# Three-layer compressed interaction network on gathered embeddings, followed by an MLP

A Trainium2 kernel in raw Bass, and a series of changes to it. Each change is traced through the code, then its result is given.

The batch is cut into 16 tiles of four blocks. Pool gathers 39 embedding fields per tile into `emb`, ScalarE spreads them into `emb_rep`, PE transposes one block at a time into `x_rep`, and SP builds shifted and replicated copies through `x_scratch`. VectorE multiplies pairs into the rings of `prod` and into `stage`, while ScalarE and Pool split some products into high and low float32r parts for PE, which accumulates the three layers alternately in the two banks of `acc`. The steps are skewed, with layer 0 one block ahead, layer 2 one block behind, and the first and last steps peeled from the hardware loops. Counting semaphores order everything, many of their wait values coming from `slots_before` and `group_index`; a three-layer MLP then runs over the reduced sums.

## The inputs

The reference program's inputs, by name, type and shape:

~~~text
dense_ctx: float32 [2048, 16]
ids: int32 [2048, 39]
tbl_0: float32 [125000, 16]
tbl_1: float32 [125000, 16]
tbl_2: float32 [125000, 16]
tbl_3: float32 [125000, 16]
tbl_4: float32 [1250, 16]
tbl_5: float32 [125000, 16]
tbl_6: float32 [1250, 16]
tbl_7: float32 [1000, 16]
tbl_8: float32 [1000, 16]
tbl_9: float32 [12500, 16]
tbl_10: float32 [125000, 16]
tbl_11: float32 [12500, 16]
tbl_12: float32 [1000, 16]
tbl_13: float32 [1250, 16]
tbl_14: float32 [1000, 16]
tbl_15: float32 [125000, 16]
tbl_16: float32 [1000, 16]
tbl_17: float32 [1250, 16]
tbl_18: float32 [12500, 16]
tbl_19: float32 [1250, 16]
tbl_20: float32 [1250, 16]
tbl_21: float32 [125000, 16]
tbl_22: float32 [12500, 16]
tbl_23: float32 [1000, 16]
tbl_24: float32 [125000, 16]
tbl_25: float32 [125000, 16]
tbl_26: float32 [12500, 16]
tbl_27: float32 [1250, 16]
tbl_28: float32 [1250, 16]
tbl_29: float32 [1000, 16]
tbl_30: float32 [125000, 16]
tbl_31: float32 [1000, 16]
tbl_32: float32 [1250, 16]
tbl_33: float32 [125000, 16]
tbl_34: float32 [1000, 16]
tbl_35: float32 [1000, 16]
tbl_36: float32 [1250, 16]
tbl_37: float32 [125000, 16]
tbl_38: float32 [1250, 16]
W_top1: float32 [272, 512]
b_top1: float32 [512]
W_top2: float32 [512, 256]
b_top2: float32 [256]
W_top3: float32 [256, 1]
L0_rec_W0: float32 [1521, 128]
L0_rec_W1: float32 [2496, 128]
L0_rec_W2: float32 [2496, 128]
L0_rec_b0: float32 [128]
L0_rec_b1: float32 [128]
L0_rec_b2: float32 [128]
~~~

## The kernel

This version passes the check below.

~~~python
from contextlib import ExitStack
from functools import partial
import numpy as np
import concourse.bass as bass
from concourse import mybir
F32 = mybir.dt.float32
F32R = mybir.dt.float32r
I32 = mybir.dt.int32
ALU = mybir.AluOpType
ACT = mybir.ActivationFunctionType
AX = mybir.AxisListType
P = 128
BATCH = 2048
FIELDS = 39
DIM = 16
TILES = BATCH // P
DB = 4
BPT = DIM // DB
BLOCKS = TILES * BPT
COLS = DB * P
LAYER = 128
HIDDEN = LAYER // 2
DELTAS = 3
OFFSETS = FIELDS // 2 + 1
K0 = -(-OFFSETS // DELTAS)
ROWS0 = FIELDS * DELTAS
FQ = 4
GB = 32
KF = -(-FIELDS // FQ)
NG = HIDDEN // GB
XROWS = FIELDS + K0 * DELTAS - 1
PAIR = 2
SG = KF // PAIR
KINDS = ("F" * -(-K0 // PAIR), "PNDPDPPNPN", "PNDPDPPNNN")
SLOTS = tuple(len(k) for k in KINDS)
WHOLE_W = [(layer, i) for layer in (1, 2) for i in range(SLOTS[layer]) if KINDS[layer][i] == "N"]
SPLIT_W = [(layer, i) for layer in (1, 2) for i in range(SLOTS[layer]) if KINDS[layer][i] != "N"]
N_RING = 4
RAW_RING = 2
P_RING = 4
D_RING = 4
GATHERS = (11, 10, 10, 8)
SCR = 4
XC = 2
READ0_AFTER, READ1_AFTER = (7,9,9), (7,9,9)
READ_X_AFTER = 5
SUM01_AFTER = 5
FIRST_AFTER = (5, 6, 8, 9)
assert all(KINDS[1][i] != "D" for i in (*READ0_AFTER, READ_X_AFTER, SUM01_AFTER))
assert all(KINDS[2][i] != "D" for i in (*READ1_AFTER, *FIRST_AFTER))
DENSE = 16
H1, H2 = 512, 256
M1, M2 = H1 // P, H2 // P
CHUNKS = BATCH // COLS
assert SLOTS[1] == SLOTS[2] == NG * SG and KF % PAIR == 0 and BPT == 4 and SCR == BPT
assert sum(GATHERS) == FIELDS
def slots_before(kinds, layer, m, i=0):
    s1, s2 = (sum(k in kinds for k in KINDS[n]) for n in (1, 2))
    within = sum(k in kinds for k in KINDS[layer][:i])
    peeled = isinstance(m, int)
    last = s1 + (s1 + s2) * (BLOCKS - 2)
    if layer == 1:
        if peeled and m in (0, BLOCKS - 1):
            return (0 if m == 0 else last) + within
        return m * (s1 + s2) + (within - s2)
    if peeled and m >= BLOCKS - 2:
        return last + s1 + (m - (BLOCKS - 2)) * s2 + within
    return m * (s1 + s2) + (2 * s1 + within)
for _kinds, _ring, _size in (("N", N_RING, 1), ("P", RAW_RING, 1), ("P", P_RING, 1), ("D", D_RING, PAIR)):
    assert BPT * _size * sum(k in _kinds for ks in KINDS[1:] for k in ks) % _ring == 0
def vector_order(layer):
    tiles = [(i, k) for i in range(SLOTS[layer]) if KINDS[layer][i] == "D" for k in range(PAIR)]
    order, open_tile = [], None
    for i in range(SLOTS[layer]):
        if KINDS[layer][i] == "D":
            continue
        order.append(("slot", i))
        if open_tile:
            order.append(("rest", *open_tile))
            open_tile = None
        if tiles and tiles[0][0] <= i + 1:
            open_tile = tiles.pop(0)
            order.append(("mult", *open_tile))
    if open_tile:
        order.append(("rest", *open_tile))
    assert not tiles and order[-1] == ("slot", SLOTS[layer] - 1)
    return order
def group_index(layer, m):
    peeled = isinstance(m, int)
    if layer == 0:
        return m if peeled and m < 2 else m * 3 - 3
    if layer == 1:
        if peeled and m == 0:
            return 2
        return 3 * m if peeled and m == BLOCKS - 1 else m * 3 + 1
    if peeled and m >= BLOCKS - 2:
        return 3 * (BLOCKS - 1) + 1 + (m - (BLOCKS - 2))
    return m * 3 + 5
def build(nc, ids, tables, dense_t, w0a, w0b, w_whole, w_split, b_cin, wt1, bt1, wt2, bt2, wt3, y):
    with ExitStack() as ctx:
        def sb(name, shape, dt=F32):
            return ctx.enter_context(nc.sbuf_tensor(name, shape, dt))
        def ps(name, shape):
            return ctx.enter_context(nc.psum_tensor(name, shape, F32))
        def sem(name):
            return ctx.enter_context(nc.semaphore(name))
        x_scratch = nc.dram_tensor("x_scratch", (SCR, XROWS, COLS), F32)
        z_scratch = nc.dram_tensor("z_scratch", (2, P, BATCH), F32)
        ids_tile = sb("ids_tile", [P, FIELDS], I32)
        emb = sb("emb", [P, FIELDS * DIM])
        emb_rep = sb("emb_rep", [P, DIM, ROWS0])
        ident = sb("ident", [P, P])
        x_t = sb("x_t", [ROWS0, COLS])
        x_shift = sb("x_shift", [P, K0, COLS])
        x_copy = sb("x_copy", [P, XC, KF, COLS])
        prod = sb("prod", [P, SLOTS[0] + N_RING + RAW_RING, PAIR, COLS])
        p_hi = sb("p_hi", [P, P_RING, PAIR, COLS], F32R)
        p_lo = sb("p_lo", [P, P_RING, PAIR, COLS], F32R)
        d_hi = sb("d_hi", [P, D_RING, COLS], F32R)
        d_lo = sb("d_lo", [P, D_RING, COLS], F32R)
        w0_sb = sb("w0_sb", [ROWS0, K0, LAYER])
        w_sb = sb("w_sb", [P, len(WHOLE_W), PAIR, LAYER])
        w_hi = sb("w_hi", [P, len(SPLIT_W), PAIR, LAYER], F32R)
        w_lo = sb("w_lo", [P, len(SPLIT_W), PAIR, LAYER], F32R)
        w_staged = x_copy[:, 1, :, :].rearrange("p k c -> p (k c)")[:, 0:len(SPLIT_W) * PAIR * LAYER]
        b_sb = sb("b_sb", [P, 3])
        direct01 = sb("direct01", [P, 2, COLS])
        direct2 = sb("direct2", [P, COLS])
        part01 = sb("part01", [P, BPT, P])
        part2 = sb("part2", [P, BPT, P])
        z01 = sb("z01", [P, P])
        z2 = sb("z2", [P, P])
        bt1_sb = sb("bt1_sb", [P, M1])
        bt2_sb = sb("bt2_sb", [P, M2])
        wt3_sb = sb("wt3_sb", [P, M2])
        z_all = x_copy[:, 0, 0:2 * CHUNKS, :].rearrange("p (k c) n -> p k c n", k=2)
        h1 = x_copy[:, 1, 0:2 * M1, :].rearrange("p (a m) n -> p a m n", a=2)
        h2 = prod[:, 0:2, :, :]
        y_sb = prod[0:1, 2:4, :, :].rearrange("p a b n -> p (a b) n")
        shift_flat = x_shift[:, :, :].rearrange("p k n -> p (k n)")
        wt1_z = shift_flat[:, 0:2 * H1].rearrange("p (k n) -> p k n", k=2)
        wt1_d = shift_flat[0:DENSE, 2 * H1:3 * H1]
        dense_sb = shift_flat[0:DENSE, 3 * H1:3 * H1 + BATCH]
        wt2_sb = emb_rep[:, :, :].rearrange("p d f -> p (d f)")[:, 0:M1 * H2].rearrange("p (k n) -> p k n", k=M1)
        x_rep = ps("x_rep", [ROWS0, COLS])
        hid = [ps(f"hid{layer}", [P, NG, COLS]) for layer in (1, 2)]
        acc = ps("acc", [P, 2, COLS])
        stage = ps("stage", [P, COLS])
        ids_loaded = sem("ids_loaded")
        w_loaded = sem("w_loaded")
        mlp_w_loaded = sem("mlp_w_loaded")
        w0_summed = sem("w0_summed")
        w_rounded = sem("w_rounded")
        w_parted = sem("w_parted")
        ident_zeroed = sem("ident_zeroed")
        ident_ready = sem("ident_ready")
        gathers_begun = sem("gathers_begun")
        gathered = sem("gathered")
        emb_copied = sem("emb_copied")
        transposed = sem("transposed")
        x_t_ready = sem("x_t_ready")
        scratch_written = sem("scratch_written")
        shift_loaded = sem("shift_loaded")
        copy_loaded = [sem(f"copy_loaded{i}") for i in range(SG)]
        first_ready = sem("first_ready")
        first_used = sem("first_used")
        prod_ready = sem("prod_ready")
        whole_used = sem("whole_used")
        hi_ready = sem("hi_ready")
        lo_ready = sem("lo_ready")
        split_used = sem("split_used")
        tile_staged = sem("tile_staged")
        tile_hi = sem("tile_hi")
        tile_lo = sem("tile_lo")
        tile_used = sem("tile_used")
        group_read = sem("group_read")
        hidden_ready = [sem(f"hidden_ready{layer}") for layer in (1, 2)]
        reduced = sem("reduced")
        parts01 = sem("parts01")
        parts2 = sem("parts2")
        z01_ready = sem("z01_ready")
        z2_ready = sem("z2_ready")
        z_written = sem("z_written")
        z_loaded = sem("z_loaded")
        last_z_loaded = sem("last_z_loaded")
        mlp1_done = sem("mlp1_done")
        mlp2_done = sem("mlp2_done")
        mlp3_done = sem("mlp3_done")
        h1_ready = sem("h1_ready")
        h2_ready = sem("h2_ready")
        y_ready = sem("y_ready")
        y_written = sem("y_written")
        block = ctx.enter_context(nc.Block())
        def prod_at(layer, r, i):
            if layer == 0:
                return i
            if KINDS[layer][i] == "N":
                return SLOTS[0] + slots_before("N", layer, r, i) % N_RING
            return SLOTS[0] + N_RING + slots_before("P", layer, r, i) % RAW_RING
        def wait_multiplied(eng, layer, m, slot):
            if layer == 0:
                eng.wait_ge(first_ready, m * SLOTS[0] + (slot + 1))
            elif KINDS[layer][slot] == "D":
                eng.wait_ge(tile_staged, slots_before("D", layer, m, slot + 1) * PAIR)
            else:
                eng.wait_ge(prod_ready, slots_before("NP", layer, m, slot + 1))
        def wait_contracted(eng, layer, m, slot):
            kind = KINDS[layer][slot]
            if kind == "F":
                eng.wait_ge(first_used, m * SLOTS[0] + (slot + 1))
                return
            before = slots_before(kind, layer, m, slot + 1)
            if kind == "D":
                eng.wait_ge(tile_used, before * PAIR)
            else:
                eng.wait_ge(split_used if kind == "P" else whole_used, before)
        def steps(eng, body):
            for r in range(BPT):
                body(r, r)
            with eng.Fori(1, TILES - 1) as t:
                for j in range(BPT):
                    body(t * BPT + j, 2 * BPT + j)
            for r in range(BLOCKS - BPT, BLOCKS):
                body(r, r)
        @block.sync
        def _(sp):
            def load_ids(t):
                if isinstance(t, int):
                    first = t * FIELDS
                else:
                    first = sp.snap(t * FIELDS)
                if not (isinstance(t, int) and t == 0):
                    sp.wait_ge(gathered, t * (16 * FIELDS))
                sp.dma_start(ids_tile[:, :], ids[:, bass.ds(first, FIELDS)]).then_inc(ids_loaded, 16)
            load_ids(0)
            sp.dma_start(w0_sb[:, :, :], w0a).then_inc(w_loaded, 16)
            sp.dma_start(prod[0:ROWS0, 0:2, :, :].rearrange("p a b c -> p (a b c)")[:, 0:K0 * LAYER],
                         w0b).then_inc(w_loaded, 16)
            sp.dma_start(b_sb[:, :], b_cin).then_inc(w_loaded, 16)
            sp.dma_start(w_staged, w_split).then_inc(w_loaded, 16)
            sp.dma_start(w_sb[:, :, :, :].rearrange("p a b c -> p (a b c)"), w_whole).then_inc(w_loaded, 16)
            sp.dma_start(bt1_sb[:, :], bt1).then_inc(mlp_w_loaded, 16)
            sp.dma_start(bt2_sb[:, :], bt2).then_inc(mlp_w_loaded, 16)
            sp.dma_start(wt3_sb[:, :], wt3).then_inc(mlp_w_loaded, 16)
            def load_shift(m, r):
                slot = r % SCR
                sp.wait_ge(x_t_ready, m + 1)
                sp.dma_start(x_scratch.ap()[slot, 0:FIELDS, :],
                             x_t[0:ROWS0:DELTAS, :]).then_inc(scratch_written, 16)
                sp.dma_start(x_scratch.ap()[slot, FIELDS:XROWS, :],
                             x_t[0:(XROWS - FIELDS) * DELTAS:DELTAS, :]).then_inc(scratch_written, 16)
                sp.wait_ge(scratch_written, m * 32 + 32)
                if r >= 1:
                    wait_multiplied(sp, 0, m - 1, SLOTS[0] - 1)
                for k in range(K0):
                    src = bass.AP(tensor=x_scratch, offset=(slot * XROWS + k * DELTAS) * COLS,
                                  ap=[[COLS, FIELDS], [COLS, DELTAS], [1, COLS]])
                    sp.dma_start(x_shift[0:ROWS0, k, :], src).then_inc(shift_loaded, 16)
            def load_copies(m, r):
                if r == 1:
                    sp.wait_ge(w_parted, 1)
                for i in range(SG):
                    if r == 1:
                        wait_multiplied(sp, 1, 0, i)
                    if r >= XC:
                        wait_multiplied(sp, 2, m - XC, SLOTS[2] - SG + i)
                    for q in range(FQ):
                        src = bass.AP(tensor=x_scratch, offset=((r % SCR) * XROWS + i * PAIR * FQ + q) * COLS,
                                      ap=[[0, GB], [FQ * COLS, PAIR], [1, COLS]])
                        sp.dma_start(x_copy[q * GB:(q + 1) * GB, r % XC, i * PAIR:(i + 1) * PAIR, :],
                                     src).then_inc(copy_loaded[i], 16)
            def write_z(t):
                first = t * P if isinstance(t, int) else sp.snap(t * P)
                sp.wait_ge(z01_ready, t + 1)
                sp.wait_ge(z2_ready, t + 1)
                for k, z in enumerate((z01, z2)):
                    sp.dma_start(z_scratch.ap()[k, :, bass.ds(first, P)], z[:, :]).then_inc(z_written, 16)
            load_ids(1)
            load_shift(0, 0)
            load_shift(1, 1)
            load_copies(0, 0)
            def step(n, r, t):
                if r % BPT == 2 and r < BLOCKS - 2 * BPT:
                    load_ids(t + 2)
                if r < BLOCKS - 2:
                    load_shift(n + 2, r + 2)
                if r < BLOCKS - 1:
                    load_copies(n + 1, r + 1)
                if r >= BPT and r % BPT == 2:
                    write_z(t - 1)
            for r in range(BPT):
                step(r, r, 0)
            with sp.Fori(1, TILES - 2) as t:
                for j in range(BPT):
                    step(t * BPT + j, 2 * BPT + j, t)
            for r in range(BLOCKS - 2 * BPT, BLOCKS):
                step(r, r, r // BPT)
            wait_multiplied(sp, 0, BLOCKS - 1, SLOTS[0] - 1)
            sp.wait_ge(transposed, BLOCKS)
            sp.dma_start(wt1_z, wt1[0:2 * P, :].rearrange("(k p) n -> p k n", p=P)).then_inc(mlp_w_loaded, 16)
            sp.dma_start(wt1_d, wt1[2 * P:2 * P + DENSE, :]).then_inc(mlp_w_loaded, 16)
            sp.dma_start(wt2_sb, wt2.rearrange("(k p) n -> p k n", p=P)).then_inc(mlp_w_loaded, 16)
            sp.dma_start(dense_sb, dense_t).then_inc(mlp_w_loaded, 16)
            for i in range(SLOTS[2]):
                wait_multiplied(sp, 2, BLOCKS - 2, i)
            sp.wait_ge(z_written, 32 * (TILES - 1))
            done = (CHUNKS - 1) * COLS
            for k in range(2):
                sp.dma_start(z_all[:, k, 0:CHUNKS - 1, :], z_scratch.ap()[k, :, 0:done]).then_inc(z_loaded, 16)
            write_z(TILES - 1)
            sp.wait_ge(z_written, 32 * TILES)
            for k in range(2):
                sp.dma_start(z_all[:, k, CHUNKS - 1, :], z_scratch.ap()[k, :, done:BATCH]).then_inc(last_z_loaded, 16)
            sp.wait_ge(scratch_written, 32 * BLOCKS)
        @block.gpsimd
        def _(pool):
            nc.gpsimd.memset(ident[:, :], 0.0).then_inc(ident_zeroed, 1)
            def begin_gathers(t):
                pool.wait_ge(ids_loaded, (t + 1) * 16)
                if not (isinstance(t, int) and t == 0):
                    pool.wait_ge(emb_copied, t)
                pool.sem_inc(gathers_begun, 1)
            def gather(f):
                nc.gpsimd.indirect_dma_start(
                    out=emb[:, f * DIM:(f + 1) * DIM], out_offset=None, in_=tables[f],
                    in_offset=bass.IndirectOffsetOnAxis(ap=ids_tile[:, f:f + 1], axis=0),
                ).then_inc(gathered, 16)
            def part_slot(layer, m, r, i):
                pos = prod_at(layer, r, i)
                at = slots_before("P", layer, r, i) % P_RING
                pool.wait_ge(hi_ready, slots_before("P", layer, m, i + 1))
                nc.gpsimd.tensor_tensor(p_lo[:, at, :, :], prod[:, pos, :, :],
                                        p_hi[:, at, :, :].bitcast(F32), ALU.subtract).then_inc(lo_ready, 1)
            p_slots = [[i for i in range(SLOTS[layer]) if KINDS[layer][i] == "P"] for layer in range(3)]
            def step(n, r, t):
                if r < 2:
                    todo = [f for f in range(FIELDS) if f % 2 == r]
                elif r < BLOCKS - BPT - 2:
                    f = sum(GATHERS[:(r - 2) % BPT])
                    todo = list(range(f, f + GATHERS[(r - 2) % BPT]))
                else:
                    todo = []
                work = [(1, n, r, i) for i in p_slots[1]]
                if r >= 1:
                    work += [(2, n - 1, r - 1, i) for i in p_slots[2]]
                for i, w in enumerate(work):
                    part_slot(*w)
                    if i == 1 and todo and r % BPT == 2:
                        begin_gathers(t + 2)
                    if i >= 2 and todo:
                        gather(todo.pop(0))
                for f in todo:
                    gather(f)
            begin_gathers(0)
            for f in range(FIELDS):
                gather(f)
            pool.wait_ge(ident_zeroed, 1)
            nc.gpsimd.affine_select(out=ident[:, :], in_=ident[:, :], compare_op=ALU.not_equal, fill=1.0,
                                    base=0, pattern=[[-1, P]], channel_multiplier=1).then_inc(ident_ready, 1)
            begin_gathers(1)
            for r in range(BPT):
                step(r, r, 0)
            with pool.Fori(1, TILES - 2) as t:
                for j in range(BPT):
                    step(t * BPT + j, 2 * BPT + j, t)
            for r in range(BLOCKS - 2 * BPT, BLOCKS):
                step(r, r, r // BPT)
            for i in p_slots[2]:
                part_slot(2, BLOCKS - 1, BLOCKS - 1, i)
        @block.scalar
        def _(act):
            def copy_emb(t):
                act.wait_ge(gathered, (t + 1) * (16 * FIELDS))
                if not (isinstance(t, int) and t == 0):
                    act.wait_ge(transposed, t * BPT)
                src = emb[:, :].rearrange("p (f d) -> p d f", d=DIM).unsqueeze(3).to_broadcast([P, DIM, FIELDS, DELTAS])
                dst = emb_rep[:, :, :].rearrange("p d (f j) -> p d f j", j=DELTAS)
                nc.scalar.activation(dst, src, ACT.Copy).then_inc(emb_copied, 1)
            def read_x(m, r):
                act.wait_ge(transposed, m + 1)
                if r >= 1:
                    act.wait_ge(scratch_written, m * 32)
                nc.scalar.activation(x_t[:, :], x_rep[:, :], ACT.Copy).then_inc(x_t_ready, 1)
            def read_hidden(layer, m, r, g):
                wait_contracted(act, layer, m, SLOTS[layer] - 1)
                if r >= 1:
                    for i in range(g * SG, (g + 1) * SG):
                        if i == (g + 1) * SG - 1 or KINDS[layer + 1][i + 1:(g + 1) * SG].count("D") == 0 and KINDS[layer + 1][i] == "D":
                            wait_multiplied(act, layer + 1, m - 1, i)
                for q in range(FQ):
                    last = nc.scalar.activation(
                        hid[layer][q * GB:(q + 1) * GB, g, :],
                        acc[g * GB:(g + 1) * GB, group_index(layer, r) % 2, :], ACT.Relu,
                        bias=b_sb[g * GB:(g + 1) * GB, layer:layer + 1])
                last.then_inc(hidden_ready[layer], 1)
            def read_direct(layer, m, r):
                wait_contracted(act, layer, m, SLOTS[layer] - 1)
                bank = acc[:, group_index(layer, r) % 2, :]
                if layer < 2:
                    if layer == 0 and r >= 2:
                        act.wait_ge(reduced, m - 1)
                    nc.scalar.activation(direct01[layer * HIDDEN:(layer + 1) * HIDDEN, r % 2, :],
                                         bank[HIDDEN:LAYER, :], ACT.Relu,
                                         bias=b_sb[HIDDEN:LAYER, layer:layer + 1]).then_inc(group_read, 1)
                else:
                    if r >= 1:
                        act.wait_ge(parts2, m)
                    nc.scalar.activation(direct2[:, :], bank, ACT.Relu,
                                         bias=b_sb[:, layer:layer + 1]).then_inc(group_read, 1)
            def round_slot(layer, m, r, i):
                pos = prod_at(layer, r, i)
                index = slots_before("P", layer, r, i)
                act.wait_ge(prod_ready, slots_before("NP", layer, m, i + 1))
                if index >= P_RING:
                    act.wait_ge(split_used, slots_before("P", layer, m, i) + (1 - P_RING))
                nc.scalar.activation(p_hi[:, index % P_RING, :, :], prod[:, pos, :, :], ACT.Copy).then_inc(hi_ready, 1)
            def round_tile(layer, m, r, i, k):
                index = slots_before("D", layer, r, i) * PAIR + k
                act.wait_ge(tile_staged, slots_before("D", layer, m, i) * PAIR + (k + 1))
                if index >= D_RING:
                    act.wait_ge(tile_used, slots_before("D", layer, m, i) * PAIR + (k + 1 - D_RING))
                nc.scalar.activation(d_hi[:, index % D_RING, :], stage[:, :], ACT.Copy).then_inc(tile_hi, 1)
            def round_layer(layer, m, r, between):
                for what, i, *k in vector_order(layer):
                    if what == "slot" and KINDS[layer][i] == "P":
                        round_slot(layer, m, r, i)
                    if what == "mult":
                        round_tile(layer, m, r, i, *k)
                    for after, read in between:
                        if what == "slot" and i == after:
                            read()
            act.wait_ge(w_loaded, 16 * 5)
            nc.scalar.activation(w_hi[:, :, :, :].rearrange("p a b c -> p (a b c)"), w_staged,
                                 ACT.Copy).then_inc(w_rounded, 1)
            copy_emb(0)
            read_x(0, 0)
            read_x(1, 1)
            read_hidden(0, 0, 0, 0)
            read_hidden(0, 0, 0, 1)
            read_direct(0, 0, 0)
            def step(n, r, t):
                def read_last_layer():
                    if r >= 2:
                        read_direct(2, n - 2, r - 2)
                def read_first_layer(part):
                    if r < BLOCKS - 1:
                        if part < NG:
                            read_hidden(0, n + 1, r + 1, part)
                        else:
                            read_direct(0, n + 1, r + 1)
                def read_next_x():
                    if r < BLOCKS - 2:
                        read_x(n + 2, r + 2)
                def read_middle_layer(part):
                    if part < NG:
                        read_hidden(1, n, r, part)
                    else:
                        read_direct(1, n, r)
                if r % BPT == 2 and r < BLOCKS - BPT:
                    copy_emb(t + 1)
                round_layer(1, n, r, [(3, read_last_layer), (READ_X_AFTER, read_next_x)]
                            + [(i, partial(read_first_layer, part)) for part, i in enumerate(READ0_AFTER)])
                middle = [(i, partial(read_middle_layer, part)) for part, i in enumerate(READ1_AFTER)]
                if r >= 1:
                    round_layer(2, n - 1, r - 1, middle)
                else:
                    for _, read in middle:
                        read()
            for r in range(BPT):
                step(r, r, 0)
            with act.Fori(1, TILES - 1) as t:
                for j in range(BPT):
                    step(t * BPT + j, 2 * BPT + j, t)
            for r in range(BLOCKS - BPT, BLOCKS):
                step(r, r, TILES - 1)
            round_layer(2, BLOCKS - 1, BLOCKS - 1,
                        [(1, lambda: read_direct(2, BLOCKS - 2, BLOCKS - 2))])
            read_direct(2, BLOCKS - 1, BLOCKS - 1)
            act.wait_ge(mlp_w_loaded, 16 * 7)
            def read_h1(c):
                for i in range(0, M1, 2):
                    act.wait_ge(mlp1_done, M1 * c + i + 1)
                    if c >= 2:
                        act.wait_ge(mlp2_done, M2 * (c - 1))
                    nc.scalar.activation(h1[:, c % 2, i, :], hid[i // NG][:, i % NG, :], ACT.Relu,
                                         bias=bt1_sb[:, i:i + 1]).then_inc(h1_ready, 1)
            def read_h2(c):
                act.wait_ge(mlp2_done, M2 * c + 1)
                if c >= 2:
                    act.wait_ge(mlp3_done, c - 1)
                nc.scalar.activation(h2[:, c % 2, 0, :], acc[:, 0, :], ACT.Relu,
                                     bias=bt2_sb[:, 0:1]).then_inc(h2_ready, 1)
            def write_y(c):
                act.wait_ge(mlp3_done, c + 1)
                nc.scalar.activation(y_sb[:, c, :], stage[0:1, :], ACT.Copy).then_inc(y_ready, 1)
                act.wait_ge(y_ready, c + 1)
                act.dma_start(y[:, c * COLS:(c + 1) * COLS], y_sb[:, c, :]).then_inc(y_written, 16)
            read_h1(0)
            for c in range(CHUNKS):
                if c + 1 < CHUNKS:
                    read_h1(c + 1)
                read_h2(c)
                if c >= 1:
                    write_y(c - 1)
            write_y(CHUNKS - 1)
            act.wait_ge(y_written, 16 * CHUNKS)
        @block.vector
        def _(dve):
            dve.wait_ge(w_loaded, 16 * 5)
            nc.vector.tensor_tensor(
                w0_sb[:, :, :], w0_sb[:, :, :],
                prod[0:ROWS0, 0:2, :, :].rearrange("p a b c -> p (a b c)")[:, 0:K0 * LAYER]
                .rearrange("p (k s) -> p k s", k=K0), ALU.add).then_inc(w0_summed, 1)
            dve.wait_ge(w_rounded, 1)
            nc.vector.tensor_tensor(
                w_lo[:, :, :, :].rearrange("p a b c -> p (a b c)"), w_staged,
                w_hi[:, :, :, :].rearrange("p a b c -> p (a b c)").bitcast(F32),
                ALU.subtract).then_inc(w_parted, 1)
            dve.wait_ge(w0_summed, 1)
            def free_slot(layer, m, r, i):
                kind = KINDS[layer][i]
                ring = N_RING if kind == "N" else RAW_RING
                if slots_before(kind, layer, r, i) >= ring:
                    dve.wait_ge(whole_used if kind == "N" else lo_ready,
                                slots_before(kind, layer, m, i) + (1 - ring))
                return prod_at(layer, r, i)
            def products0(m, r, i):
                if i == 0:
                    dve.wait_ge(shift_loaded, (m + 1) * (16 * K0))
                    dve.wait_ge(transposed, m + 1)
                if r >= 1:
                    dve.wait_ge(first_used, m * SLOTS[0] + (i + 1 - SLOTS[0]))
                k, n = i * PAIR, min(PAIR, K0 - i * PAIR)
                nc.vector.tensor_tensor(
                    prod[0:ROWS0, i, 0:n, :],
                    x_rep[:, :].unsqueeze(1).to_broadcast([ROWS0, n, COLS]),
                    x_shift[0:ROWS0, k:k + n, :], ALU.mult).then_inc(first_ready, 1)
            def products(layer, m, r, between):
                for n, (what, i, *tile) in enumerate(vector_order(layer)):
                    g, pair = divmod(i, SG)
                    index = slots_before("D", layer, r, i) * PAIR + sum(tile)
                    count = slots_before("D", layer, m, i) * PAIR + sum(tile)
                    if what != "rest":
                        if g == 0 and not sum(tile):
                            dve.wait_ge(copy_loaded[pair], (m + 1) * (16 * FQ))
                        if n == 0 or i == SG:
                            dve.wait_ge(hidden_ready[layer - 1], m * NG + (g + 1))
                    left = hid[layer - 1][:, g, :]
                    if what == "slot":
                        slot = free_slot(layer, m, r, i)
                        nc.vector.tensor_tensor(
                            prod[:, slot, :, :], left.unsqueeze(1).to_broadcast([P, PAIR, COLS]),
                            x_copy[:, r % XC, pair * PAIR:(pair + 1) * PAIR, :], ALU.mult).then_inc(prod_ready, 1)
                    if what == "mult":
                        if index >= 1:
                            dve.wait_ge(tile_lo, count)
                        nc.vector.tensor_tensor(stage[:, :], left, x_copy[:, r % XC, pair * PAIR + tile[0], :],
                                                ALU.mult).then_inc(tile_staged, 1)
                    if what == "rest":
                        dve.wait_ge(tile_hi, count + 1)
                        nc.vector.tensor_tensor(d_lo[:, index % D_RING, :], stage[:, :],
                                                d_hi[:, index % D_RING, :].bitcast(F32),
                                                ALU.subtract).then_inc(tile_lo, 1)
                    for after, work in between:
                        if what == "slot" and i == after:
                            work()
            def sum_block(direct, part, slot):
                return nc.vector.tensor_reduce(
                    part[:, slot, :], direct.rearrange("p (d b) -> p b d", d=DB), AX.X, ALU.add)
            def sum_tile(part, z):
                return nc.vector.tensor_reduce(z[:, :], part[:, :, :].rearrange("p j b -> p b j"), AX.X, ALU.add)
            def sum01(m, r, t):
                dve.wait_ge(group_read, group_index(1, m) + 1)
                if r >= BPT and r % BPT == 0:
                    dve.wait_ge(z01_ready, t)
                sum_block(direct01[:, r % 2, :], part01, r % BPT).then_inc(reduced, 1)
                if r % BPT == BPT - 1:
                    dve.wait_ge(reduced, m + 1)
                    if r >= BPT:
                        dve.wait_ge(z_written, t * 32)
                    sum_tile(part01, z01).then_inc(z01_ready, 1)
            def sum2(m, r, t):
                dve.wait_ge(group_read, group_index(2, m) + 1)
                if r >= BPT and r % BPT == 0:
                    dve.wait_ge(z2_ready, t)
                sum_block(direct2[:, :], part2, r % BPT).then_inc(parts2, 1)
                if r % BPT == BPT - 1:
                    dve.wait_ge(parts2, m + 1)
                    if r >= BPT:
                        dve.wait_ge(z_written, t * 32)
                    sum_tile(part2, z2).then_inc(z2_ready, 1)
            for m in range(2):
                for i in range(SLOTS[0]):
                    products0(m, m, i)
            def step(n, r, t):
                sums = []
                if r >= 1:
                    sums = [(SUM01_AFTER, partial(sum01, n - 1, r - 1, t if r % BPT >= 1 else t - 1))]
                products(1, n, r, sums)
                if r >= 2:
                    sum2(n - 2, r - 2, t if r % BPT >= 2 else t - 1)
                firsts = []
                if r < BLOCKS - 2:
                    firsts = [(after, partial(products0, n + 2, r + 2, i)) for i, after in enumerate(FIRST_AFTER)]
                if r >= 1:
                    products(2, n - 1, r - 1, firsts)
                else:
                    for _, first in firsts:
                        first()
            for r in range(BPT):
                step(r, r, 0)
            with dve.Fori(1, TILES - 1) as t:
                for j in range(BPT):
                    step(t * BPT + j, 2 * BPT + j, t)
            for r in range(BLOCKS - BPT, BLOCKS):
                step(r, r, TILES - 1)
            products(2, BLOCKS - 1, BLOCKS - 1, [])
            sum2(BLOCKS - 2, BLOCKS - 2, TILES - 1)
            sum01(BLOCKS - 1, BLOCKS - 1, TILES - 1)
            sum2(BLOCKS - 1, BLOCKS - 1, TILES - 1)
            dve.wait_ge(mlp_w_loaded, 16 * 7)
            def bias_relu(out, bank, bias):
                return nc.vector.tensor_scalar(out, bank, bias, 0.0, ALU.add, ALU.max)
            def read_h1(c):
                for i in range(1, M1, 2):
                    dve.wait_ge(mlp1_done, M1 * c + i + 1)
                    if c >= 2:
                        dve.wait_ge(mlp2_done, M2 * (c - 1))
                    bias_relu(h1[:, c % 2, i, :], hid[i // NG][:, i % NG, :],
                              bt1_sb[:, i:i + 1]).then_inc(h1_ready, 1)
            read_h1(0)
            for c in range(CHUNKS):
                if c + 1 < CHUNKS:
                    read_h1(c + 1)
                dve.wait_ge(mlp2_done, M2 * (c + 1))
                if c >= 2:
                    dve.wait_ge(mlp3_done, c - 1)
                bias_relu(h2[:, c % 2, 1, :], acc[:, 1, :], bt2_sb[:, 1:2]).then_inc(h2_ready, 1)
        @block.tensor
        def _(pe):
            def transpose_block(m, r, t):
                pe.wait_ge(emb_copied, t + 1)
                if r >= 1:
                    wait_multiplied(pe, 0, m - 1, SLOTS[0] - 1)
                    pe.wait_ge(x_t_ready, m)
                for d in range(DB):
                    last = nc.tensor.transpose(x_rep[:, d * P:(d + 1) * P], emb_rep[:, (r % BPT) * DB + d, :],
                                               ident[:, :])
                last.then_inc(transposed, 1)
            def contract(layer, m, r):
                bank = acc[:, group_index(layer, r) % 2, :]
                if group_index(layer, r) >= 2:
                    pe.wait_ge(group_read, group_index(layer, m) - 1)
                def product(w, rhs, first=False, last=False):
                    return nc.tensor.matmul(bank, w, rhs, start=first, stop=last)
                order = [item for item in vector_order(layer) if item[0] != "mult"]
                for n, (_, i, *tile) in enumerate(order):
                    kind = KINDS[layer][i]
                    start, stop = n == 0, n == len(order) - 1
                    if kind in "FN":
                        wait_multiplied(pe, layer, m, i)
                        slot = prod_at(layer, r, i)
                        tiles = min(PAIR, K0 - i * PAIR) if layer == 0 else PAIR
                        for k in range(tiles):
                            if layer == 0:
                                w, rhs = w0_sb[:, i * PAIR + k, :], prod[0:ROWS0, slot, k, :]
                            else:
                                w, rhs = w_sb[:, WHOLE_W.index((layer, i)), k, :], prod[:, slot, k, :]
                            last = product(w, rhs, start and k == 0, stop and k == tiles - 1)
                        last.then_inc(whole_used if kind == "N" else first_used, 1)
                    if kind == "P":
                        e = SPLIT_W.index((layer, i))
                        at = slots_before("P", layer, r, i) % P_RING
                        pe.wait_ge(hi_ready, slots_before("P", layer, m, i + 1))
                        for k in range(PAIR):
                            product(w_hi[:, e, k, :], p_hi[:, at, k, :], start and k == 0)
                            product(w_lo[:, e, k, :], p_hi[:, at, k, :])
                        pe.wait_ge(lo_ready, slots_before("P", layer, m, i + 1))
                        for k in range(PAIR):
                            last = product(w_hi[:, e, k, :], p_lo[:, at, k, :], False, stop and k == PAIR - 1)
                        last.then_inc(split_used, 1)
                    if kind == "D":
                        e, k = SPLIT_W.index((layer, i)), tile[0]
                        at = (slots_before("D", layer, r, i) * PAIR + k) % D_RING
                        pe.wait_ge(tile_lo, slots_before("D", layer, m, i) * PAIR + (k + 1))
                        product(w_hi[:, e, k, :], d_hi[:, at, :], start)
                        product(w_lo[:, e, k, :], d_hi[:, at, :])
                        product(w_hi[:, e, k, :], d_lo[:, at, :], False, stop).then_inc(tile_used, 1)
            def mlp1(c):
                pe.wait_ge(z_loaded if c < CHUNKS - 1 else last_z_loaded, 32)
                for i in range(M1):
                    bank, cols = hid[i // NG][:, i % NG, :], slice(i * P, (i + 1) * P)
                    if c >= 1:
                        pe.wait_ge(h1_ready, M1 * c)
                    nc.tensor.matmul(bank, wt1_z[:, 0, cols], z_all[:, 0, c, :], start=True, stop=False)
                    nc.tensor.matmul(bank, wt1_z[:, 1, cols], z_all[:, 1, c, :], start=False, stop=False)
                    nc.tensor.matmul(bank, wt1_d[:, cols], dense_sb[:, c * COLS:(c + 1) * COLS],
                                     start=False, stop=True).then_inc(mlp1_done, 1)
            def mlp2(c):
                pe.wait_ge(h1_ready, M1 * (c + 1))
                if c >= 1:
                    pe.wait_ge(h2_ready, M2 * c)
                for i in range(M2):
                    for k in range(M1):
                        last = nc.tensor.matmul(acc[:, i, :], wt2_sb[:, k, i * P:(i + 1) * P], h1[:, c % 2, k, :],
                                                start=(k == 0), stop=(k == M1 - 1))
                    last.then_inc(mlp2_done, 1)
            def mlp3(c):
                pe.wait_ge(h2_ready, M2 * (c + 1))
                if c >= 1:
                    pe.wait_ge(y_ready, c)
                for k in range(M2):
                    last = nc.tensor.matmul(stage[0:1, :], wt3_sb[:, k:k + 1], h2[:, c % 2, k, :],
                                            start=(k == 0), stop=(k == M2 - 1))
                last.then_inc(mlp3_done, 1)
            pe.wait_ge(ident_ready, 1)
            transpose_block(0, 0, 0)
            transpose_block(1, 1, 0)
            pe.wait_ge(w0_summed, 1)
            contract(0, 0, 0)
            pe.wait_ge(w_parted, 1)
            def step(n, r, t):
                if r < BLOCKS - 2:
                    transpose_block(n + 2, r + 2, t if r % BPT < 2 else t + 1)
                if r < BLOCKS - 1:
                    contract(0, n + 1, r + 1)
                contract(1, n, r)
                if r >= 1:
                    contract(2, n - 1, r - 1)
            for r in range(BPT):
                step(r, r, 0)
            with pe.Fori(1, TILES - 1) as t:
                for j in range(BPT):
                    step(t * BPT + j, 2 * BPT + j, t)
            for r in range(BLOCKS - BPT, BLOCKS):
                step(r, r, TILES - 1)
            contract(2, BLOCKS - 1, BLOCKS - 1)
            pe.wait_ge(mlp_w_loaded, 16 * 7)
            pe.wait_ge(group_read, 3 * BLOCKS)
            mlp1(0)
            for c in range(CHUNKS):
                if c + 1 < CHUNKS:
                    mlp1(c + 1)
                mlp2(c)
                if c >= 1:
                    mlp3(c - 1)
            mlp3(CHUNKS - 1)
def kernel(**inputs):
    import concourse.bacc as bacc
    from concourse.bass_utils import run_bass_kernel_spmd
    nc = bacc.Bacc("TRN2", target_bir_lowering=False, num_devices=1)
    arrays = {}
    def given(name, a):
        a = np.ascontiguousarray(a)
        arrays[name] = a
        return nc.dram_tensor(name, a.shape, mybir.dt.from_np(a.dtype), kind="ExternalInput").ap()
    def arr(name):
        return np.asarray(inputs[name])
    ids = given("ids_in", arr("ids").reshape(TILES, P, FIELDS).transpose(1, 0, 2).reshape(P, TILES * FIELDS))
    tables = [given(f"tbl_{f}_in", arr(f"tbl_{f}")) for f in range(FIELDS)]
    dense_t = given("dense_t_in", arr("dense_ctx").T)
    w = arr("L0_rec_W0").reshape(FIELDS, FIELDS, LAYER)
    pairs = [np.zeros((FIELDS, DELTAS, K0, LAYER), w.dtype) for _ in range(2)]
    fields = np.arange(FIELDS)
    for k in range(K0):
        for j in range(DELTAS):
            delta = k * DELTAS + j
            if delta < OFFSETS:
                pairs[0][:, j, k] = w[fields, (fields + delta) % FIELDS]
                if delta > 0:
                    pairs[1][:, j, k] = w[(fields + delta) % FIELDS, fields]
    w0a = given("w0a_in", pairs[0].reshape(ROWS0, K0, LAYER))
    w0b = given("w0b_in", pairs[1].reshape(ROWS0, K0 * LAYER))
    def by_tile(w):
        full = np.zeros((KF * FQ, HIDDEN, LAYER), w.dtype)
        full[:FIELDS] = w.reshape(FIELDS, HIDDEN, LAYER)
        return full.reshape(KF, FQ, NG, GB, LAYER).transpose(1, 3, 2, 0, 4).reshape(P, NG * SG, PAIR * LAYER)
    w12 = np.stack([by_tile(arr("L0_rec_W1")), by_tile(arr("L0_rec_W2"))], axis=1)
    w_whole, w_split = (given(name, np.stack([w12[:, layer - 1, i] for layer, i in which], axis=1).reshape(P, -1))
                        for name, which in (("w_whole_in", WHOLE_W), ("w_split_in", SPLIT_W)))
    b_cin = given("b_cin_in", np.stack([arr(f"L0_rec_b{i}") for i in range(3)], axis=1))
    wt1 = given("wt1_in", arr("W_top1"))
    bt1 = given("bt1_in", arr("b_top1").reshape(M1, P).T)
    wt2 = given("wt2_in", arr("W_top2"))
    bt2 = given("bt2_in", arr("b_top2").reshape(M2, P).T)
    wt3 = given("wt3_in", arr("W_top3").reshape(M2, P).T)
    y = nc.dram_tensor("y_out", (1, BATCH), F32, kind="ExternalOutput").ap()
    build(nc, ids, tables, dense_t, w0a, w0b, w_whole, w_split, b_cin, wt1, bt1, wt2, bt2, wt3, y)
    result = run_bass_kernel_spmd(nc, [arrays], core_ids=[0])
    return result.results[0]["y_out"].reshape(BATCH, 1)
~~~

## The check

Each version is built for the chip and then run in the instruction-level simulator with its race detector on. The run must end, and the outputs must be finite and agree with the reference within bounds. A version can fail by a data race (a PSUM bank conflict among them), a semaphore race, a deadlock, NaN or inf, wrong values, a read of memory that it has not written, or a refusal by the build. The simulator fills memory that was never written with NaN and refuses most reads of bytes that still belong to an earlier tile.

## Change 1, to the kernel above

~~~diff
--- before.py
+++ after.py
@@ -39,15 +39,18 @@
 RAW_RING = 2
 P_RING = 4
 D_RING = 4
-GATHERS = (11, 10, 10, 8)
+GATHERS = (12, 12, 11, 4)
+FIRST_GATHERS = 31
 SCR = 4
 XC = 2
-READ0_AFTER, READ1_AFTER = (7,9,9), (7,9,9)
+READ0_AFTER, READ1_AFTER = (7, 9, 9), (7, 9, 9)
+READ2_AFTER = 3
 READ_X_AFTER = 5
+EMB_AFTER = 5
 SUM01_AFTER = 5
 FIRST_AFTER = (5, 6, 8, 9)
-assert all(KINDS[1][i] != "D" for i in (*READ0_AFTER, READ_X_AFTER, SUM01_AFTER))
-assert all(KINDS[2][i] != "D" for i in (*READ1_AFTER, *FIRST_AFTER))
+assert all(KINDS[1][i] != "D" for i in (*READ0_AFTER, READ2_AFTER, READ_X_AFTER, SUM01_AFTER))
+assert all(KINDS[2][i] != "D" for i in (*READ1_AFTER, READ2_AFTER, EMB_AFTER, *FIRST_AFTER))
 DENSE = 16
 H1, H2 = 512, 256
 M1, M2 = H1 // P, H2 // P
@@ -334,7 +337,7 @@
             p_slots = [[i for i in range(SLOTS[layer]) if KINDS[layer][i] == "P"] for layer in range(3)]
             def step(n, r, t):
                 if r < 2:
-                    todo = [f for f in range(FIELDS) if f % 2 == r]
+                    todo = list(range(FIRST_GATHERS + r, FIELDS, 2))
                 elif r < BLOCKS - BPT - 2:
                     f = sum(GATHERS[:(r - 2) % BPT])
                     todo = list(range(f, f + GATHERS[(r - 2) % BPT]))
@@ -358,6 +361,8 @@
             nc.gpsimd.affine_select(out=ident[:, :], in_=ident[:, :], compare_op=ALU.not_equal, fill=1.0,
                                     base=0, pattern=[[-1, P]], channel_multiplier=1).then_inc(ident_ready, 1)
             begin_gathers(1)
+            for f in range(FIRST_GATHERS):
+                gather(f)
             for r in range(BPT):
                 step(r, r, 0)
             with pool.Fori(1, TILES - 2) as t:
@@ -384,9 +389,10 @@
             def read_hidden(layer, m, r, g):
                 wait_contracted(act, layer, m, SLOTS[layer] - 1)
                 if r >= 1:
-                    for i in range(g * SG, (g + 1) * SG):
-                        if i == (g + 1) * SG - 1 or KINDS[layer + 1][i + 1:(g + 1) * SG].count("D") == 0 and KINDS[layer + 1][i] == "D":
-                            wait_multiplied(act, layer + 1, m - 1, i)
+                    slots = range(g * SG, (g + 1) * SG)
+                    last_d = [i for i in slots if KINDS[layer + 1][i] == "D"][-1:]
+                    for i in sorted({slots[-1], *last_d}):
+                        wait_multiplied(act, layer + 1, m - 1, i)
                 for q in range(FQ):
                     last = nc.scalar.activation(
                         hid[layer][q * GB:(q + 1) * GB, g, :],
@@ -456,11 +462,11 @@
                         read_hidden(1, n, r, part)
                     else:
                         read_direct(1, n, r)
-                if r % BPT == 2 and r < BLOCKS - BPT:
-                    copy_emb(t + 1)
-                round_layer(1, n, r, [(3, read_last_layer), (READ_X_AFTER, read_next_x)]
+                round_layer(1, n, r, [(READ2_AFTER, read_last_layer), (READ_X_AFTER, read_next_x)]
                             + [(i, partial(read_first_layer, part)) for part, i in enumerate(READ0_AFTER)])
                 middle = [(i, partial(read_middle_layer, part)) for part, i in enumerate(READ1_AFTER)]
+                if r % BPT == 1 and r < BLOCKS - BPT:
+                    middle.insert(0, (EMB_AFTER, partial(copy_emb, t + 1)))
                 if r >= 1:
                     round_layer(2, n - 1, r - 1, middle)
                 else:
@@ -474,7 +480,7 @@
             for r in range(BLOCKS - BPT, BLOCKS):
                 step(r, r, TILES - 1)
             round_layer(2, BLOCKS - 1, BLOCKS - 1,
-                        [(1, lambda: read_direct(2, BLOCKS - 2, BLOCKS - 2))])
+                        [(READ2_AFTER, lambda: read_direct(2, BLOCKS - 2, BLOCKS - 2))])
             read_direct(2, BLOCKS - 1, BLOCKS - 1)
             act.wait_ge(mlp_w_loaded, 16 * 7)
             def read_h1(c):
~~~

This gathers 31 fields of tile 1 before the steps, redistributes later gathers, moves `copy_emb` one step earlier into layer 2's rounding, and names the read positions. Two things are to be checked: whether Pool can issue every gather `copy_emb` awaits without a `hi_ready` that ScalarE raises only afterwards, and whether the `transposed` count it awaits covers the last read of `emb_rep`.

`copy_emb(t + 1)` runs after layer 2's slot 5 in step 4t + 1 and awaits `gathered` at (t + 2) * 624. Pool issues that tile's fields as 12, 12, 11 and 4 over steps 4t - 2 to 4t + 1; tile 1 gets 31 before the steps, then 4 and 4. In step 4t + 1, `work` holds layer 1's five "P" slots and then layer 2's slots 0, 3, 5 and 6, and the four gathers follow items 2 to 5. Item 5 is layer 2's slot 0, whose `hi_ready` ScalarE raises before slot 5. All 39 gathers are therefore issued without any increment that follows the copy.

The copy awaits `transposed` 4t + 4. PE transposes block 4t + 3, the tile's last, at the head of step 4t + 1, with the increment on the fourth transpose; the Trainium skill's page "TensorE: Matmul & The Clock Gate" states that matmuls complete in program order. ScalarE already awaited that count in `read_x` after layer 1's slot 5. `transpose_block` for block 4t + 4 awaits `emb_copied` t + 2, so every read of `emb_rep` is ordered.

Verdict: it passes the check.

Result: the version passed the check.

## Change 2, on top of change 1

~~~diff
--- before.py
+++ after.py
@@ -337,7 +337,7 @@
             p_slots = [[i for i in range(SLOTS[layer]) if KINDS[layer][i] == "P"] for layer in range(3)]
             def step(n, r, t):
                 if r < 2:
-                    todo = list(range(FIRST_GATHERS + r, FIELDS, 2))
+                    todo = [f for f in range(FIELDS) if f % 2 == r]
                 elif r < BLOCKS - BPT - 2:
                     f = sum(GATHERS[:(r - 2) % BPT])
                     todo = list(range(f, f + GATHERS[(r - 2) % BPT]))
@@ -361,8 +361,6 @@
             nc.gpsimd.affine_select(out=ident[:, :], in_=ident[:, :], compare_op=ALU.not_equal, fill=1.0,
                                     base=0, pattern=[[-1, P]], channel_multiplier=1).then_inc(ident_ready, 1)
             begin_gathers(1)
-            for f in range(FIRST_GATHERS):
-                gather(f)
             for r in range(BPT):
                 step(r, r, 0)
             with pool.Fori(1, TILES - 2) as t:
~~~

This drops the early batch of tile 1's gathers and issues its fields during steps 0 and 1 instead, even fields first, then odd. Two things are to be checked: whether `begin_gathers(1)` still precedes one gather of every field, and whether Pool issues all the gathers `copy_emb(1)` awaits before any `part_slot` whose `hi_ready` ScalarE raises after that copy.

`begin_gathers(1)` still stands directly ahead of `step(0, 0, 0)`. Step 0 takes the 20 even fields and step 1 the 19 odd ones, so each of the 39 is gathered once, after `emb_copied` 1. That place holds.

`copy_emb(1)` runs in step 1 after layer 2's slot 5 and awaits `gathered` 2 * 624 = 1248. Step 0 issues its 20 gathers without touching layer 2. In step 1 `work` has nine items: layer 1's five "P" slots, then layer 2's slots 0, 3, 5 and 6. One gather follows each item from index 2, so six are out after slot 5, and `gathered` stands at 624 + 26 * 16 = 1040. Thirteen gathers remain, all behind the `part_slot` of slot 6.

That `part_slot` awaits `hi_ready` 2 * 5 + 4 = 14. ScalarE has raised 5 + 5 + 3 = 13; the fourteenth is `round_slot` for slot 6, which follows the copy. ScalarE waits for Pool's gathers and Pool for ScalarE's rounding. VectorE also halts, at the "rest" of tile (4, 0), because that tile's `tile_hi` comes after the copy too. The circle is closed.

Verdict: it deadlocks.

Result: the version deadlocked.

~~~text
DeadlockException: Deadlock detected!
simulate(): machine quiescent with 49 timeline(s) still parked — deadlock:
  core 0 I-1048: parked on SemWait { wait: SyncWait { sync_type: semaphore, id: 124, ant_name: Some("hi_ready"), wait_mode: sem_ge_imm, wait_value: Some(14), wait_reg: None }, receive_overhead_ns: 35 }
  core 0 I-1050: parked on DeviceAcquire { device: Engine { engine: Pool, component: WAIT_STAGE }, role: OTHER, parts: DeviceParts { mask: 65535, mode: 0 } }
  core 0 I-167: parked on SemWait { wait: SyncWait { sync_type: semaphore, id: 122, ant_name: Some("prod_ready"), wait_mode: sem_ge_imm, wait_value: Some(22), wait_reg: None }, receive_overhead_ns: 0 }
[cut]
~~~

## Change 3, on top of change 1

~~~diff
--- before.py
+++ after.py
@@ -31,11 +31,11 @@
 XROWS = FIELDS + K0 * DELTAS - 1
 PAIR = 2
 SG = KF // PAIR
-KINDS = ("F" * -(-K0 // PAIR), "PNDPDPPNPN", "PNDPDPPNNN")
+KINDS = ("N" * -(-K0 // PAIR), "PNDPDPPNPN", "PNDPDPPNPN")
 SLOTS = tuple(len(k) for k in KINDS)
 WHOLE_W = [(layer, i) for layer in (1, 2) for i in range(SLOTS[layer]) if KINDS[layer][i] == "N"]
 SPLIT_W = [(layer, i) for layer in (1, 2) for i in range(SLOTS[layer]) if KINDS[layer][i] != "N"]
-N_RING = 4
+N_RING = 8
 RAW_RING = 2
 P_RING = 4
 D_RING = 4
~~~

This marks layer 0's slots "N" instead of "F", turns layer 2's slot 8 from "N" to "P", and doubles `N_RING` to 8. Two things are to be checked: whether the enlarged `prod` fits in an SBUF partition beside the other buffers, and whether `contract` for layer 0 still raises `first_used`, on which `products0` waits.

`prod` has `SLOTS[0] + N_RING + RAW_RING` = 14 slots of 4,096 bytes, so it takes 57,344 bytes per partition, 16,384 more than with a ring of 4. Ahead of `w_lo`, in `sb` order, also stand `x_copy` 40,960, `p_hi` and `p_lo` 32,768, `d_hi` and `d_lo` 16,384, `x_shift` 14,336, `w_hi` 14,336, `w_sb` 6,144, `w0_sb` 3,584 and the first five small buffers 12,700: together 198,556. `SPLIT_W` now has 14 entries, so `w_lo` needs 14,336 and would end at 212,892 even without padding. The buffers after it add 11,308, a total of 224,200.

The Trainium skill's page "SBUF — State Buffer" gives ≈208 KiB usable, about 212,992 bytes. At most 100 bytes would be left behind `w_lo`, less any padding, with over 11 KB still unplaced, so allocation fails at it or just behind it while `build` runs.

A second fault lies behind it: with layer 0 marked "N", `contract` raises only `whole_used`, and `products0(1, 1, 0)` would await `first_used` 1 for ever. Allocation comes before any instruction executes, so the memory limit is met first.

Verdict: the build refuses it.

Result: the version was refused by the build.

~~~text
AssertionError: ran out of SBUF while allocating tensor w_lo (dt.float32r[128, 14, 2, 128]); need 14336B, have 14272B (base=215072, top=229344)
  line 794, in kernel: build(nc, ids, tables, dense_t, w0a, w0b, w_whole, w_split, b_cin, wt1, bt1, wt2, bt2, wt3, y)
  line 127, in build: w_lo = sb("w_lo", [P, len(SPLIT_W), PAIR, LAYER], F32R)
  line 105, in sb: return ctx.enter_context(nc.sbuf_tensor(name, shape, dt))
~~~
